# A change to a kernel

A Trainium2 kernel in raw Bass. Each change is traced through the code before it is run; then its result is given, and at the end why.

## The inputs

From the reference program:

~~~python
kernel_name = 'mk_seq_preln_d1_jaxref_r8_be46c2'
~~~

The reference program's inputs, by name, type and shape:

~~~text
L0_attn_x: float32 [16, 256, 128]
L0_attn_ln1_g: float32 [128]
L0_attn_ln1_b: float32 [128]
L0_attn_Wk: float32 [128, 128]
L0_attn_Wv: float32 [128, 128]
L0_attn_Wr: float32 [128, 128]
L0_attn_Wo: float32 [128, 128]
L0_attn_time_decay: float32 [128]
L0_attn_time_first: float32 [128]
L0_attn_mix_k: float32 [128]
L0_attn_mix_v: float32 [128]
L0_attn_mix_r: float32 [128]
L0_attn_ln2_g: float32 [128]
L0_attn_ln2_b: float32 [128]
L0_attn_Wfk: float32 [128, 512]
L0_attn_Wfv: float32 [512, 128]
L0_attn_Wfr: float32 [128, 128]
L0_ffn_w12: float32 [8, 512, 128]
L0_ffn_w3: float32 [8, 128, 256]
L0_ffn_gate_w: float32 [8, 128]
~~~

## The kernel

This version passes the check below. Parts that the changes do not touch are left out, as marked.

~~~python
import concourse.bass as bass
from concourse import mybir
from concourse.alu_op_type import AluOpType as ALU
from contextlib import ExitStack
F32 = mybir.dt.float32
I32 = mybir.dt.int32
U32 = mybir.dt.uint32
ACT = mybir.ActivationFunctionType
B, L, D = 16, 256, 128
P = 128
TOKENS = B * L
TILES = TOKENS // P
TPC = 4
CT = TPC * P
BPC = CT // L
CHUNKS = TILES // TPC
FFN = 4 * D
FB = FFN // P
E, H = 8, 256
LN_EPS = 1e-5
WKV_EPS = 1e-8
VEC = {n: i for i, n in enumerate(
    ["ln1_g", "ln1_b", "mix_k", "mix_v", "mix_r", "ln2_g", "ln2_b", "time_decay", "time_first"])}
WOFF = {}
# ... lines 25 to 28 left out
WCOLS = _at
TOPK = 2
ROW = D + 2
REGION = TOKENS + P
SLOTS = TOKENS * TOPK // P + E
IDLE = E
RESULTS = TOKENS * TOPK
BUFS = 8
NOWHERE = 2 * RESULTS
def build(nc, x_in, w_in, v_in, w12_in, w3_in, out):
    ctx = ExitStack()
    with ctx:
        def sb(name, shape, dt=F32):
            return ctx.enter_context(nc.sbuf_tensor(name, shape, dt))
        def bank(name):
            return ctx.enter_context(nc.psum_tensor(name, [P, CT], F32))
        def sem(name):
            return ctx.enter_context(nc.semaphore(name))
        x_all = sb("x_all", [P, TILES, D])
        w_sb = sb("w_sb", [P, WCOLS])
        vec = sb("vec", [P, len(VEC)])
        ident = sb("ident", [P, P])
        decay = sb("decay", [P, CT])
        ew = sb("ew", [P, 2])
        neg_half = sb("neg_half", [P, 2 * TPC])
        st1 = sb("st1", [P, TPC, 6]); mv1 = sb("mv1", [P, TPC, 2]); dm1 = sb("dm1", [P, TPC])
        st2 = sb("st2", [P, TPC, 6]); mv2 = sb("mv2", [P, TPC, 2]); dm2 = sb("dm2", [P, TPC])
        st3 = sb("st3", [P, TPC, 6]); mv3 = sb("mv3", [P, TPC, 2]); dm3 = sb("dm3", [P, TPC])
        var1 = sb("var1", [P, 2 * TPC]); rs1 = sb("rs1", [P, 2 * TPC])
        var2 = sb("var2", [P, TPC]); rs2 = sb("rs2", [P, TPC])
        var3 = sb("var3", [P, TPC]); rs3 = sb("rs3", [P, TPC])
        nm1 = sb("nm1", [P, 2, TPC]); nm2 = sb("nm2", [P, TPC]); held = sb("held", [P, 1]); held2 = sb("held2", [P, 1])
        z1 = sb("z1", [P, TPC, D]); y1 = sb("y1", [P, TPC, D])
        xn = sb("xn", [P, BPC, L + 1]); dif = sb("dif", [P, BPC, L])
        mixed = [sb(f"mixed_{n}", [P, BPC, L]) for n in "kvr"]
        ek = sb("ek", [P, BPC, L]); ekv = sb("ekv", [P, CT])
        tr = sb("tr", [P, CT]); num = sb("num", [P, CT]); den = sb("den", [P, CT])
        rden = sb("rden", [P, CT]); gated = sb("gated", [P, CT]); rw = sb("rw", [P, CT])
        x2 = sb("x2", [P, TPC, D]); z2 = sb("z2", [P, TPC, D])
        yn = sb("yn", [P, BPC, L + 1]); ysum = sb("ysum", [P, BPC, L])
        trr = sb("trr", [P, CT]); hr = sb("hr", [P, FB, CT]); kk = sb("kk", [P, FB, CT])
        ffn = sb("ffn", [P, CT]); x3 = sb("x3", [P, TPC, D]); xm = sb("xm", [P, TPC, D]); xmT = sb("xmT", [P, CT])
# ... lines 71 to 86 left out
        xg = [sb(f"xg{n}", [P, ROW]) for n in range(BUFS)]
        xgT = [sb(f"xgT{n}", [P, P]) for n in range(2)]
# ... lines 89 to 93 left out
        rows_d = nc.dram_tensor("rows_d", [E * REGION + IDLE * P, ROW], F32, kind="Internal").ap()
        res_d = nc.dram_tensor("res_d", [RESULTS, D], F32, kind="Internal").ap()
        p_tr = bank("p_tr"); p_k = bank("p_k"); p_v = bank("p_v"); p_r = bank("p_r")
        p_tok = bank("p_tok"); p_h = [bank("p_h0"), bank("p_h1")]; p_f = bank("p_f")
        names = """x_first x_second x_rest weights_in vecs_in zeroed ident_ready halves ew_ready ew2_ready decay_ready
        ln1_stats ln1_halves ln1_sums ln1_sq ln1_mean ln1_moments ln1_var ln1_rstd z1_ready nm1_ready nm2_ready y1_ready z1_T xn_ready dif_ready
        mixed_ready kvr_done k_done v_done exp_done gate_r ekv_ready num_ready den_ready den_eps rden_ready gated_ready rw_ready
        wo_done x2_ready res_ready ln2_stats ln2_halves ln2_sums ln2_sq ln2_mean ln2_moments ln2_var ln2_rstd z2_ready z2_T yn_ready ysum_ready
        rr_done trr_ready fk_done relu_done kk_ready fv_done ffn_ready x3_ready
        ln3_stats ln3_halves ln3_sums ln3_sq ln3_mean x3_kept ln3_moments ln3_var ln3_rstd xm_ready xm_T xmT_ready scores_done stored
        pads consts scores_in picking both_ready gap_ready egap_ready
        esum_ready prob1 prob2 chunk_seen_ready seen_ready rank_done spot_ready spots_ready pos_ready rows_copied ids_in
        dispatched idle_filled pad_filled total_done total_int table_steps table_w table_row act_held act_held2 w12_in w3_in
# ... lines 107 to 109 left out
        S = {n: sem(n) for n in names}
        def W(n):
            a, b = WOFF[n]
            return w_sb[:, a:b]
        def V(n):
            return vec[:, VEC[n]:VEC[n] + 1]
        def after(eng, name, count):
            if isinstance(count, int) and count <= 0:
                return
            eng.wait_ge(S[name], count)
        def tiles_of(c):
            return bass.ds(c * TPC, TPC)
        block = ctx.enter_context(nc.Block())
        def pipeline(eng, steps, count=CHUNKS, unroll=1, held=1):
            lags = [lag for _, lag in steps]
            first, last = min(lags), count - 1 + max(lags)
            lo, hi = max(lags) + held, count - 1 + min(lags)
            hi -= (hi + 1 - lo) % unroll
            def turn(i, known):
                for step, lag in steps:
                    if not isinstance(i, int) or 0 <= i - lag < count:
                        step(i - lag, (known - lag) % unroll)
            for i in range(first, lo):
                turn(i, i)
            with eng.Fori(lo, hi + 2 - unroll, unroll) as i:
                for u in range(unroll):
                    turn(i + u, lo + u)
            for i in range(hi + 1, last + 1):
                turn(i, i)
        def after_loaded(eng, s, u):
            eng.wait_ge(S[f"xg_loaded{u}"], 16 // BUFS * (s - u) + 16)
        @block.sync
        def _(sp):
            sp.dma_start(x_all[:, 0:TPC, :], x_in[:, 0:TPC, :]).then_inc(S["x_first"], 16)
            sp.dma_start(x_all[:, TPC:2 * TPC, :], x_in[:, TPC:2 * TPC, :]).then_inc(S["x_second"], 16)
            sp.dma_start(x_all[:, 2 * TPC:, :], x_in[:, 2 * TPC:, :]).then_inc(S["x_rest"], 16)
            def keep(c, _):
                after(sp, "x3_ready", c + 1)
                sp.dma_start(x_all[:, tiles_of(c), :], x3[:, :, :]).then_inc(S["x3_kept"], 16)
            pipeline(sp, [(keep, 0)])
            sp.wait_ge(S["total_int"], 1)
            sp.wait_ge(S["pads"], 3)
            for e in range(E):
                n = sp.value_load(total_i[0:1, e:e + 1], min_val=0, max_val=TOKENS)
                sp.dma_start(rows_d[bass.ds(n + e * REGION, P), :], pad[:, :]).then_inc(S["pad_filled"], 16)
            sp.wait_ge(S["pad_filled"], 16 * E)
            sp.wait_ge(S["idle_filled"], 16)
            sp.wait_ge(S["dispatched"], 16 * TILES * TOPK)
            sp.wait_ge(S["table_row"], 1)
            def load(s, u):
                row = sp.value_load(slot_row[0:1, bass.ds(s, 1)], min_val=0, max_val=E * REGION + (IDLE - 1) * P)
                after(sp, f"scattered{u}", 16 // BUFS * (s - u))
                sp.dma_start(xg[u][:, :], rows_d[bass.ds(row, P), :]).then_inc(S[f"xg_loaded{u}"], 16)
            pipeline(sp, [(load, 0)], SLOTS, BUFS, BUFS)
            for u in range(BUFS):
                sp.wait_ge(S[f"scattered{u}"], 16 * SLOTS // BUFS)
            res_v = res_d.rearrange("(p t k) d -> p t k d", p=P, k=TOPK)
            for c in range(CHUNKS):
                sp.dma_start(o_all[:, c * TPC:(c + 1) * TPC, :, :], res_v[:, c * TPC:(c + 1) * TPC, :, :])\
                    .then_inc(S[f"o_in{c}"], 16)
        @block.gpsimd
        def _(pool):
# ... lines 172 to 196 left out
            def ln1_power(c, _):
# ... lines 198 to 200 left out
                pool.tensor_tensor(rs1[:, :], var1[:, :], neg_half[:, :], ALU.pow).then_inc(S["ln1_rstd"], 1)
                after(pool, "ln1_rstd", c + 1)
                pool.tensor_tensor(nm1[:, :, :], rs1[:, :].rearrange("p (k t) -> p k t", k=2),
                                   mv1[:, :, 0:1].rearrange("p t o -> p o t").to_broadcast([P, 2, TPC]), ALU.mult)\
                    .then_inc(S["nm1_ready"], 1)
            def difference(c, _):
                after(pool, "xn_ready", c + 1)
                after(pool, "mixed_ready", c)
                pool.tensor_tensor(dif[:, :, :], xn[:, :, 1:L + 1], xn[:, :, 0:L], ALU.subtract)\
                    .then_inc(S["dif_ready"], 1)
            def ln2_power(c, _):
                after(pool, "ln2_var", c + 1)
                after(pool, "z2_ready", c)
                pool.tensor_tensor(rs2[:, :], var2[:, :], neg_half[:, 0:TPC], ALU.pow).then_inc(S["ln2_rstd"], 1)
                after(pool, "ln2_rstd", c + 1)
                pool.tensor_tensor(nm2[:, :], rs2[:, :], mv2[:, :, 0], ALU.mult).then_inc(S["nm2_ready"], 1)
            def add_residual(c, _):
                after(pool, "x2_ready", c + 1)
                pool.tensor_tensor(x_all[:, tiles_of(c), :], x_all[:, tiles_of(c), :], x2[:, :, :], ALU.add)\
                    .then_inc(S["res_ready"], 1)
            def shift_sum(c, _):
                after(pool, "yn_ready", c + 1)
                after(pool, "fk_done", FB * c)
                pool.tensor_tensor(ysum[:, :, :], yn[:, :, 1:L + 1], yn[:, :, 0:L], ALU.add)\
                    .then_inc(S["ysum_ready"], 1)
# ... lines 226 to 228 left out
                pool.tensor_tensor(rs3[:, :], var3[:, :], neg_half[:, 0:TPC], ALU.pow).then_inc(S["ln3_rstd"], 1)
            def dispatch(c, tiles):
                if 0 in tiles:
                    after(pool, "rows_copied", c + 1)
                    after(pool, "ids_in", c + 1)
                    after(pool, "prob2", c + 1)
                    after(pool, "pos_ready", c + 1)
                for t in tiles:
                    for k in range(TOPK):
                        pool.indirect_dma_start(
                            out=rows_d[:, :], out_offset=bass.IndirectOffsetOnAxis(ap=pos[:, k, t:t + 1], axis=0),
                            in_=rows[:, t, k, :], in_offset=None, bounds_check=c + E * REGION, oob_is_err=False)\
                            .then_inc(S["dispatched"], 16)
            pipeline(pool, [(shift_sum, 1), (ln1_power, -1), (lambda c, _: dispatch(c, [0, 1]), 3), (difference, -1),
                            (lambda c, _: dispatch(c, [2, 3]), 3), (ln3_power, 1), (ln2_power, 0), (add_residual, 0)])
            def scatter(s, u):
                after(pool, "yo_ready", s + 1)
                pool.indirect_dma_start(
                    out=res_d[:, :], out_offset=bass.IndirectOffsetOnAxis(ap=xg[u][:, D:D + 1].bitcast(U32), axis=0),
                    in_=yo[u][:, :], in_offset=None, bounds_check=s + RESULTS, oob_is_err=False)\
                    .then_inc(S[f"scattered{u}"], 16)
            pipeline(pool, [(scatter, 0)], SLOTS, BUFS, BUFS)
        @block.scalar
        def _(act):
# ... lines 253 to 263 left out
            act.wait_ge(S["zeroed"], 2)
            def normed_x(c, _):
                after(act, "z1_T", c + 1)
                after(act, "mixed_ready", c)
                act.activation(xn[:, :, 1:L + 1], p_tr[:, :].rearrange("p (b l) -> p b l", b=BPC), ACT.Identity,
                               bias=V("ln1_b"), scale=V("ln1_g")).then_inc(S["xn_ready"], 1)
            def first_apply(c, _):
                after(act, "nm1_ready", c + 1)
                after(act, "z1_T", c)
                after(act, "act_held", c)
                act.activation(held[:, :], V("mix_k"), ACT.Copy).then_inc(S["act_held"], 1)
                for t in range(TPC):
                    xt = x_all[:, bass.ds(c * TPC + t, 1), :].rearrange("p o d -> p (o d)")
                    last = act.activation(z1[:, t, :], xt, ACT.Identity, scale=rs1[:, TPC + t:TPC + t + 1], bias=nm1[:, 1, t:t + 1])
                last.then_inc(S["z1_ready"], 1)
# ... lines 279 to 292 left out
            def exps(c, _):
                after(act, "k_done", c + 1)
                after(act, "den_ready", c)
                pk = p_k[:, :].rearrange("p (b l) -> p b l", b=BPC)
                act.activation(ek[:, :, 0:1], pk[:, :, 0:1], ACT.Exp, bias=V("time_first"))
                act.activation(ek[:, :, 1:L], pk[:, :, 1:L], ACT.Exp).then_inc(S["exp_done"], 1)
                after(act, "kvr_done", c + 1)
                after(act, "gated_ready", c)
                act.activation(tr[:, :], p_r[:, :], ACT.Tanh, scale=0.5).then_inc(S["gate_r"], 1)
            def normed_y(c, _):
                after(act, "z2_T", c + 1)
                after(act, "ysum_ready", c)
                after(act, "rr_done", c)
                act.activation(yn[:, :, 1:L + 1], p_tr[:, :].rearrange("p (b l) -> p b l", b=BPC), ACT.Identity,
                               bias=V("ln2_b"), scale=V("ln2_g")).then_inc(S["yn_ready"], 1)
            def relus(c, _):
                after(act, "rr_done", c + 1)
                after(act, "ffn_ready", c)
                act.activation(trr[:, :], p_tok[:, :], ACT.Tanh, scale=0.5).then_inc(S["trr_ready"], 1)
                after(act, "kk_ready", FB * c)
                after(act, "fv_done", c)
                for f in range(FB + 1):
                    if f < FB:
                        after(act, "fk_done", FB * c + f + 1)
                        act.activation(hr[:, f, :], p_h[f % 2][:, :], ACT.Relu, scale=0.5).then_inc(S["relu_done"], 1)
                    if f > 0:
                        after(act, "relu_done", FB * c + f)
                        act.activation(kk[:, f - 1, :], hr[:, f - 1, :], ACT.Square).then_inc(S["kk_ready"], 1)
            def normed_m(c, _):
                after(act, "xm_T", c + 1)
                after(act, "scores_done", c)
                act.activation(xmT[:, :], p_tr[:, :], ACT.Copy).then_inc(S["xmT_ready"], 1)
# ... lines 325 to 329 left out
            def gap_exp(c, _):
                after(act, "gap_ready", c + 1)
                after(act, "prob2", c)
                act.activation(egap[:, :], gap[:, :], ACT.Exp).then_inc(S["egap_ready"], 1)
            pipeline(act, [(exps, 0), (normed_m, 2), (first_apply, -1), (gap_exp, 2), (relus, 1), (normed_x, -1), (first_norm, -1),
                           (copy_rows, 2), (second_apply, 0), (normed_y, 0)])
            def turned_rows(s, u):
                after(act, "xg_T", s + 1)
                after(act, "up_done", s - 1)
                act.activation(xgT[u][:, :], p_tr[:, u * P:(u + 1) * P], ACT.Copy).then_inc(S["xgT_ready"], 1)
            def tanh(s, u):
                after(act, "up_done", s + 1)
                after(act, "gate_h_ready", s - 1)
# ... lines 343 to 345 left out
                after(act, "down_done", s - 1)
                act.activation(hidT[u][:, :, :], p_k[:, 0:2 * P].rearrange("p (j m) -> p j m", j=2), ACT.Copy)\
                    .then_inc(S["hidT_ready"], 1)
            pipeline(act, [(tanh, 0), (turned_hidden, 1), (turned_rows, -1)], SLOTS, 2, 4)
            for c in range(CHUNKS):
                act.wait_ge(S["o_add2"], c + 1)
                act.dma_start(out[:, c * TPC:(c + 1) * TPC, :], x_all[:, c * TPC:(c + 1) * TPC, :]).then_inc(S["stored"], 16)
            act.wait_ge(S["stored"], 16 * CHUNKS)
        @block.tensor
        def _(pe):
            pe.wait_ge(S["ident_ready"], 1)
            pe.wait_ge(S["weights_in"], 16)
            pe.wait_ge(S["consts"], 8)
            def turn_tiles(src, done):
                for t in range(TPC):
                    mm = pe.transpose(p_tr[:, t * P:(t + 1) * P], src[:, t, :], ident[:, :])
                mm.then_inc(S[done], 1)
            def turn_x(c, _):
                after(pe, "z1_ready", c + 1)
                after(pe, "xmT_ready", c - 2)
                after(pe, "yn_ready", c - 1)
                turn_tiles(z1, "z1_T")
            def kvr(c, _):
                after(pe, "mixed_ready", c + 1)
                after(pe, "exp_done", c)
                pe.matmul(p_k[:, :], W("Wk"), mixed[0][:, :, :].rearrange("p b l -> p (b l)"), start=True, stop=True)\
                    .then_inc(S["k_done"], 1)
                after(pe, "ekv_ready", c)
                pe.matmul(p_v[:, :], W("Wv"), mixed[1][:, :, :].rearrange("p b l -> p (b l)"), start=True, stop=True)\
                    .then_inc(S["v_done"], 1)
                after(pe, "gate_r", c)
                after(pe, "spot_ready", c - 2)
                pe.matmul(p_r[:, :], W("Wr"), mixed[2][:, :, :].rearrange("p b l -> p (b l)"), start=True, stop=True)\
                    .then_inc(S["kvr_done"], 1)
            def attn_out(c, _):
                after(pe, "rw_ready", c + 1)
                after(pe, "trr_ready", c)
                for t in range(TPC):
                    mm = pe.matmul(p_tok[:, t * P:(t + 1) * P], rw[:, t * P:(t + 1) * P], W("Wo"),
                                   start=True, stop=True)
                mm.then_inc(S["wo_done"], 1)
            def turn_y(c, _):
                after(pe, "z2_ready", c + 1)
                after(pe, "xn_ready", c + 2 if not isinstance(c, int) else min(c + 2, CHUNKS))
                turn_tiles(z2, "z2_T")
            def ffn_in(c, _):
                after(pe, "yn_ready", c + 1)
                after(pe, "x2_ready", c + 1)
                for t in range(TPC):
                    tile = yn[:, t // 2, 1 + (t % 2) * P:1 + (t % 2 + 1) * P]
                    mm = pe.matmul(p_tok[:, t * P:(t + 1) * P], tile, W("Wfr"), start=True, stop=True)
                mm.then_inc(S["rr_done"], 1)
                after(pe, "ysum_ready", c + 1)
                for f in range(FB):
                    after(pe, "relu_done", FB * c + f - 1)
                    pe.matmul(p_h[f % 2][:, :], W("Wfk")[:, f * P:(f + 1) * P],
                              ysum[:, :, :].rearrange("p b l -> p (b l)"), start=True, stop=True)\
                        .then_inc(S["fk_done"], 1)
            def ffn_out(c, _):
                after(pe, "kk_ready", FB * (c + 1))
                after(pe, "ffn_ready", c)
                for t in range(TPC):
                    for f in range(FB):
                        mm = pe.matmul(p_f[:, t * P:(t + 1) * P], kk[:, f, t * P:(t + 1) * P],
                                       W("Wfv")[:, f * P:(f + 1) * P], start=(f == 0), stop=(f == FB - 1))
                mm.then_inc(S["fv_done"], 1)
            def turn_m(c, _):
                after(pe, "xm_ready", c + 1)
                after(pe, "yn_ready", c + 2 if not isinstance(c, int) else min(c + 2, CHUNKS))
                turn_tiles(xm, "xm_T")
# ... lines 416 to 421 left out
            def ranks(c, _):
# ... lines 423 to 429 left out
                              start=False, stop=False)
                pe.matmul(r, ones[:, :], seen[:, :].rearrange("p (o e) -> p o e", o=1).to_broadcast([P, TPC, E]),
                          start=False, stop=True).then_inc(S["rank_done"], 1)
            pipeline(pe, [(kvr, 0), (turn_m, 2), (scores, 2), (ffn_in, 1), (turn_x, -1), (ranks, 2), (ffn_out, 1), (attn_out, 0), (turn_y, 0)])
            pe.wait_ge(S["seen_ready"], CHUNKS + 1)
            pe.wait_ge(S["spot_ready"], CHUNKS)
            pe.matmul(p_r[:, 0:E], ones[:, :], seen[:, :], start=True, stop=True).then_inc(S["total_done"], 1)
# ... lines 437 to 439 left out
            def turn_rows(s, u):
                after_loaded(pe, s, u)
                after(pe, "xgT_ready", s - 1)
                pe.transpose(p_tr[:, (u % 2) * P:(u % 2 + 1) * P], xg[u][:, 0:D], ident[:, :]).then_inc(S["xg_T"], 1)
            def up(s, u):
                w = pe.value_load(slot_w[0:1, bass.ds(s, 1)], min_val=0, max_val=E - 1)
                after(pe, "xgT_ready", s + 1)
# ... lines 447 to 461 left out
                    mm = pe.matmul(p_y[:, 0:D], hidT[u % 2][:, j, :], w3_sb[:, bass.ds(w * (2 * D) + j * D, D)],
                                   start=(j == 0), stop=(j == 1))
                mm.then_inc(S["down_done"], 1)
            pipeline(pe, [(up, 0), (down, 2), (turn_hidden, 1), (turn_rows, -1)], SLOTS, BUFS, BUFS)
        @block.vector
        def _(dve):
            dve.wait_ge(S["ew2_ready"], 1)
# ... lines 469 to 472 left out
            dve.wait_ge(S["decay_ready"], 2)
            dve.memset(seen[:, :], 0.0).then_inc(S["seen_ready"], 1)
            dve.wait_ge(S["consts"], 8)
            def moments(src, st, mv, dm, which, c):
                for t in range(TPC):
                    last = dve.bn_stats(st[:, t, :], src(t))
                last.then_inc(S[which + "_stats"], 1)
                after(dve, which + "_stats", c + 1)
                dve.tensor_tensor(dm[:, :], st[:, :, 1], st[:, :, 4], ALU.subtract).then_inc(S[which + "_halves"], 1)
                dve.tensor_tensor(mv[:, :, :], st[:, :, 1:3], st[:, :, 4:6], ALU.add).then_inc(S[which + "_sums"], 1)
                after(dve, which + "_halves", c + 1)
                dve.tensor_tensor(dm[:, :], dm[:, :], dm[:, :], ALU.mult).then_inc(S[which + "_sq"], 1)
                after(dve, which + "_sums", c + 1)
                dve.tensor_scalar(mv[:, :, 0], mv[:, :, 0], -0.5, None, ALU.mult).then_inc(S[which + "_mean"], 1)
                after(dve, which + "_sq", c + 1)
                dve.scalar_tensor_tensor(out=mv[:, :, 1], in0=dm[:, :], scalar=D / 4, in1=mv[:, :, 1],
                                         op0=ALU.mult, op1=ALU.add).then_inc(S[which + "_moments"], 1)
                after(dve, which + "_moments", c + 1)
            def ln1(c, _):
                if isinstance(c, int) and c < 2:
                    dve.wait_ge(S["x_first" if c == 0 else "x_second"], 16)
                else:
                    dve.wait_ge(S["x_rest"], 16)
                moments(lambda t: x_all[:, bass.ds(c * TPC + t, 1), :].rearrange("p o d -> p (o d)"), st1, mv1, dm1, "ln1", c)
                v = mv1[:, :, 1]
                dve.tensor_scalar(var1[:, 0:TPC], v, 1.0 / D, LN_EPS, ALU.mult, ALU.add)
                dve.tensor_scalar(var1[:, TPC:], v, (1.0 + LN_EPS) / D, LN_EPS * LN_EPS, ALU.mult, ALU.add)\
                    .then_inc(S["ln1_var"], 1)
            def mixes(c, _):
                after(dve, "dif_ready", c + 1)
                after(dve, "kvr_done", c)
                for n, m in enumerate(["mix_k", "mix_v", "mix_r"]):
                    last = dve.scalar_tensor_tensor(out=mixed[n][:, :, :], in0=dif[:, :, :], scalar=V(m),
                                                    in1=xn[:, :, 0:L], op0=ALU.mult, op1=ALU.add)
                last.then_inc(S["mixed_ready"], 1)
            def wkv(c, _):
                after(dve, "exp_done", c + 1)
                after(dve, "v_done", c + 1)
                ekf = ek[:, :, :].rearrange("p b l -> p (b l)")
                dve.tensor_tensor(ekv[:, :], ekf, p_v[:, :], ALU.mult).then_inc(S["ekv_ready"], 1)
                dve.tensor_tensor_scan(den[:, :], decay[:, :], ekf, 0.0, ALU.mult, ALU.add).then_inc(S["den_ready"], 1)
                after(dve, "den_ready", c + 1)
                dve.tensor_scalar(den[:, :], den[:, :], WKV_EPS, None, ALU.add).then_inc(S["den_eps"], 1)
                after(dve, "ekv_ready", c + 1)
                dve.tensor_tensor_scan(num[:, :], decay[:, :], ekv[:, :], 0.0, ALU.mult, ALU.add)\
                    .then_inc(S["num_ready"], 1)
                after(dve, "den_eps", c + 1)
                dve.reciprocal(rden[:, :], den[:, :]).then_inc(S["rden_ready"], 1)
                after(dve, "gate_r", c + 1)
                after(dve, "num_ready", c + 1)
                dve.scalar_tensor_tensor(out=gated[:, :], in0=tr[:, :], scalar=1.0, in1=num[:, :],
                                         op0=ALU.add, op1=ALU.mult).then_inc(S["gated_ready"], 1)
                after(dve, "gated_ready", c + 1)
                after(dve, "rden_ready", c + 1)
                after(dve, "wo_done", c)
                dve.tensor_tensor(rw[:, :], gated[:, :], rden[:, :], ALU.mult).then_inc(S["rw_ready"], 1)
            def ln2(c, _):
# ... lines 530 to 533 left out
                                         scalar=0.5, in1=y1[:, :, :], op0=ALU.mult, op1=ALU.add)\
                    .then_inc(S["x2_ready"], 1)
                after(dve, "x2_ready", c + 1)
                moments(lambda t: x2[:, t, :], st2, mv2, dm2, "ln2", c)
                dve.tensor_scalar(var2[:, :], mv2[:, :, 1], 1.0 / D, LN_EPS, ALU.mult, ALU.add).then_inc(S["ln2_var"], 1)
            def ln3(c, _):
                after(dve, "fv_done", c + 1)
                after(dve, "trr_ready", c + 1)
                dve.scalar_tensor_tensor(out=ffn[:, :], in0=trr[:, :], scalar=1.0, in1=p_f[:, :],
                                         op0=ALU.add, op1=ALU.mult).then_inc(S["ffn_ready"], 1)
                after(dve, "ffn_ready", c + 1)
                after(dve, "res_ready", c + 1)
                after(dve, "x3_kept", 16 * c)
                dve.scalar_tensor_tensor(out=x3[:, :, :], in0=ffn[:, :].rearrange("p (t d) -> p t d", t=TPC),
                                         scalar=0.5, in1=x_all[:, tiles_of(c), :], op0=ALU.mult, op1=ALU.add)\
                    .then_inc(S["x3_ready"], 1)
                after(dve, "x3_ready", c + 1)
                moments(lambda t: x3[:, t, :], st3, mv3, dm3, "ln3", c)
                dve.tensor_scalar(var3[:, :], mv3[:, :, 1], 1.0 / D, LN_EPS, ALU.mult, ALU.add).then_inc(S["ln3_var"], 1)
            def ln3_apply(c, _):
                after(dve, "ln3_rstd", c + 1)
                after(dve, "xm_T", c)
                after(dve, "rows_copied", c)
                for t in range(TPC):
                    last = dve.tensor_scalar(xm[:, t, :], x3[:, t, :], mv3[:, t, 0:1], rs3[:, t:t + 1],
                                             ALU.add, ALU.mult)
                last.then_inc(S["xm_ready"], 1)
            def flat(ap, o):
                return ap.rearrange("p (t o) -> p t o", o=1).to_broadcast([P, TPC, E])
            PICKS = 11
# ... lines 564 to 606 left out
                with nc.allow_low_precision(reason="whole numbers under 2**24, summed in float32"):
                    dve.tensor_reduce(pos[:, :, :], spots[:, :, :, :], mybir.AxisListType.X, ALU.add)\
                        .then_inc(S["pos_ready"], 1)
            pipeline(dve, [(ln1, -1), (pick, 2), (wkv, 0), (place, 2), (ln3, 1), (ln2, 0), (ln3_apply, 1), (mixes, -1)])
            steps_made = [0]
            def link(ins):
                steps_made[0] += 1
                ins.then_inc(S["table_steps"], 1)
                dve.wait_ge(S["table_steps"], steps_made[0])
# ... lines 616 to 655 left out
def kernel(**inputs):
# ... lines 657 to 671 left out
    args = [nc.dram_tensor(k, v.shape, F32, kind="ExternalInput").ap() for k, v in arrays.items()]
    args.append(nc.dram_tensor("out", [P, TILES, D], F32, kind="ExternalOutput").ap())
# ... lines 674 to 677 left out
~~~

## The check

Each version is built for the chip and then run in the instruction-level simulator with its race detector on. The run must end, and the outputs must be finite and agree with the reference within bounds. A version can fail by a data race, a semaphore race, a deadlock, NaN or inf, wrong values, a read of memory that it has not written, or a refusal by the build. The simulator fills memory that was never written with NaN and refuses most reads of bytes that still belong to an earlier tile.

## Change 1, to the kernel above

~~~diff
--- before.py
+++ after.py
@@ -51,16 +51,16 @@
         decay = sb("decay", [P, CT])
         ew = sb("ew", [P, 2])
         neg_half = sb("neg_half", [P, 2 * TPC])
-        st1 = sb("st1", [P, TPC, 6]); mv1 = sb("mv1", [P, TPC, 2]); dm1 = sb("dm1", [P, TPC])
-        st2 = sb("st2", [P, TPC, 6]); mv2 = sb("mv2", [P, TPC, 2]); dm2 = sb("dm2", [P, TPC])
-        st3 = sb("st3", [P, TPC, 6]); mv3 = sb("mv3", [P, TPC, 2]); dm3 = sb("dm3", [P, TPC])
+        st1 = sb("st1", [P, TPC, 6]); mv1 = sb("mv1", [P, TPC, 2]); neg1 = sb("neg1", [P, TPC])
+        st2 = sb("st2", [P, TPC, 6]); mv2 = sb("mv2", [P, TPC, 2]); neg2 = sb("neg2", [P, TPC])
+        st3 = sb("st3", [P, TPC, 6]); mv3 = sb("mv3", [P, TPC, 2]); taken = sb("taken", [P, 3])
         var1 = sb("var1", [P, 2 * TPC]); rs1 = sb("rs1", [P, 2 * TPC])
         var2 = sb("var2", [P, TPC]); rs2 = sb("rs2", [P, TPC])
         var3 = sb("var3", [P, TPC]); rs3 = sb("rs3", [P, TPC])
         nm1 = sb("nm1", [P, 2, TPC]); nm2 = sb("nm2", [P, TPC]); held = sb("held", [P, 1]); held2 = sb("held2", [P, 1])
         z1 = sb("z1", [P, TPC, D]); y1 = sb("y1", [P, TPC, D])
-        xn = sb("xn", [P, BPC, L + 1]); dif = sb("dif", [P, BPC, L])
-        mixed = [sb(f"mixed_{n}", [P, BPC, L]) for n in "kvr"]
+        xn = sb("xn", [P, BPC, L + 1])
+        rest_mix = sb("rest_mix", [P, 3]); w_mix = sb("w_mix", [P, 3, 2, D]); wfv_half = sb("wfv_half", [P, FFN])
         ek = sb("ek", [P, BPC, L]); ekv = sb("ekv", [P, CT])
         tr = sb("tr", [P, CT]); num = sb("num", [P, CT]); den = sb("den", [P, CT])
         rden = sb("rden", [P, CT]); gated = sb("gated", [P, CT]); rw = sb("rw", [P, CT])
@@ -96,11 +96,11 @@
         p_tr = bank("p_tr"); p_k = bank("p_k"); p_v = bank("p_v"); p_r = bank("p_r")
         p_tok = bank("p_tok"); p_h = [bank("p_h0"), bank("p_h1")]; p_f = bank("p_f")
         names = """x_first x_second x_rest weights_in vecs_in zeroed ident_ready halves ew_ready ew2_ready decay_ready
-        ln1_stats ln1_halves ln1_sums ln1_sq ln1_mean ln1_moments ln1_var ln1_rstd z1_ready nm1_ready nm2_ready y1_ready z1_T xn_ready dif_ready
-        mixed_ready kvr_done k_done v_done exp_done gate_r ekv_ready num_ready den_ready den_eps rden_ready gated_ready rw_ready
-        wo_done x2_ready res_ready ln2_stats ln2_halves ln2_sums ln2_sq ln2_mean ln2_moments ln2_var ln2_rstd z2_ready z2_T yn_ready ysum_ready
-        rr_done trr_ready fk_done relu_done kk_ready fv_done ffn_ready x3_ready
-        ln3_stats ln3_halves ln3_sums ln3_sq ln3_mean x3_kept ln3_moments ln3_var ln3_rstd xm_ready xm_T xmT_ready scores_done stored
+        ln1_stats ln1_moments ln1_var ln1_rstd z1_ready nm1_ready nm2_ready y1_ready z1_T xn_ready
+        kvr_done k_done v_done exp_done gate_r ekv_ready num_ready den_ready den_eps rden_ready gated_ready rw_ready
+        wo_done x2_ready res_ready ln2_stats ln2_moments ln2_var ln2_rstd z2_ready z2_T yn_ready ysum_ready
+        rr_done trr_ready fk_done relu_done kk_ready fv_done ffn_ready x3_ready mix_rest_ready w_mixed
+        ln3_stats x3_kept ln3_moments ln3_var ln3_rstd xm_ready xm_T xmT_ready scores_done stored
         pads consts scores_in picking both_ready gap_ready egap_ready
         esum_ready prob1 prob2 chunk_seen_ready seen_ready rank_done spot_ready spots_ready pos_ready rows_copied ids_in
         dispatched idle_filled pad_filled total_done total_int table_steps table_w table_row act_held act_held2 w12_in w3_in
@@ -201,23 +201,25 @@
                 pool.tensor_tensor(rs1[:, :], var1[:, :], neg_half[:, :], ALU.pow).then_inc(S["ln1_rstd"], 1)
                 after(pool, "ln1_rstd", c + 1)
                 pool.tensor_tensor(nm1[:, :, :], rs1[:, :].rearrange("p (k t) -> p k t", k=2),
-                                   mv1[:, :, 0:1].rearrange("p t o -> p o t").to_broadcast([P, 2, TPC]), ALU.mult)\
+                                   neg1[:, :].rearrange("p (o t) -> p o t", o=1).to_broadcast([P, 2, TPC]), ALU.mult)\
                     .then_inc(S["nm1_ready"], 1)
-            def difference(c, _):
-                after(pool, "xn_ready", c + 1)
-                after(pool, "mixed_ready", c)
-                pool.tensor_tensor(dif[:, :, :], xn[:, :, 1:L + 1], xn[:, :, 0:L], ALU.subtract)\
-                    .then_inc(S["dif_ready"], 1)
             def ln2_power(c, _):
                 after(pool, "ln2_var", c + 1)
                 after(pool, "z2_ready", c)
                 pool.tensor_tensor(rs2[:, :], var2[:, :], neg_half[:, 0:TPC], ALU.pow).then_inc(S["ln2_rstd"], 1)
                 after(pool, "ln2_rstd", c + 1)
-                pool.tensor_tensor(nm2[:, :], rs2[:, :], mv2[:, :, 0], ALU.mult).then_inc(S["nm2_ready"], 1)
+                pool.tensor_tensor(nm2[:, :], rs2[:, :], neg2[:, :], ALU.mult).then_inc(S["nm2_ready"], 1)
             def add_residual(c, _):
                 after(pool, "x2_ready", c + 1)
                 pool.tensor_tensor(x_all[:, tiles_of(c), :], x_all[:, tiles_of(c), :], x2[:, :, :], ALU.add)\
                     .then_inc(S["res_ready"], 1)
+            def add_ffn(c, _):
+                after(pool, "ffn_ready", c + 1)
+                after(pool, "res_ready", c + 1)
+                after(pool, "x3_kept", 16 * c)
+                after(pool, "xm_ready", c)
+                pool.tensor_tensor(x3[:, :, :], ffn[:, :].rearrange("p (t d) -> p t d", t=TPC),
+                                   x_all[:, tiles_of(c), :], ALU.add).then_inc(S["x3_ready"], 1)
             def shift_sum(c, _):
                 after(pool, "yn_ready", c + 1)
                 after(pool, "fk_done", FB * c)
@@ -239,8 +241,7 @@
                             out=rows_d[:, :], out_offset=bass.IndirectOffsetOnAxis(ap=pos[:, k, t:t + 1], axis=0),
                             in_=rows[:, t, k, :], in_offset=None, bounds_check=c + E * REGION, oob_is_err=False)\
                             .then_inc(S["dispatched"], 16)
-            pipeline(pool, [(shift_sum, 1), (ln1_power, -1), (lambda c, _: dispatch(c, [0, 1]), 3), (difference, -1),
-                            (lambda c, _: dispatch(c, [2, 3]), 3), (ln3_power, 1), (ln2_power, 0), (add_residual, 0)])
+            pipeline(pool, [(shift_sum, 1), (ln1_power, -1), (lambda c, _: dispatch(c, [0, 1]), 3), (lambda c, _: dispatch(c, [2, 3]), 3), (add_ffn, 1), (ln3_power, 1), (ln2_power, 0), (add_residual, 0)])
             def scatter(s, u):
                 after(pool, "yo_ready", s + 1)
                 pool.indirect_dma_start(
@@ -264,7 +265,7 @@
             act.wait_ge(S["zeroed"], 2)
             def normed_x(c, _):
                 after(act, "z1_T", c + 1)
-                after(act, "mixed_ready", c)
+                after(act, "kvr_done", c)
                 act.activation(xn[:, :, 1:L + 1], p_tr[:, :].rearrange("p (b l) -> p b l", b=BPC), ACT.Identity,
                                bias=V("ln1_b"), scale=V("ln1_g")).then_inc(S["xn_ready"], 1)
             def first_apply(c, _):
@@ -296,6 +297,7 @@
                 pk = p_k[:, :].rearrange("p (b l) -> p b l", b=BPC)
                 act.activation(ek[:, :, 0:1], pk[:, :, 0:1], ACT.Exp, bias=V("time_first"))
                 act.activation(ek[:, :, 1:L], pk[:, :, 1:L], ACT.Exp).then_inc(S["exp_done"], 1)
+            def tanh_r(c, _):
                 after(act, "kvr_done", c + 1)
                 after(act, "gated_ready", c)
                 act.activation(tr[:, :], p_r[:, :], ACT.Tanh, scale=0.5).then_inc(S["gate_r"], 1)
@@ -305,19 +307,21 @@
                 after(act, "rr_done", c)
                 act.activation(yn[:, :, 1:L + 1], p_tr[:, :].rearrange("p (b l) -> p b l", b=BPC), ACT.Identity,
                                bias=V("ln2_b"), scale=V("ln2_g")).then_inc(S["yn_ready"], 1)
-            def relus(c, _):
+            def gate_y(c, _):
                 after(act, "rr_done", c + 1)
                 after(act, "ffn_ready", c)
                 act.activation(trr[:, :], p_tok[:, :], ACT.Tanh, scale=0.5).then_inc(S["trr_ready"], 1)
-                after(act, "kk_ready", FB * c)
-                after(act, "fv_done", c)
-                for f in range(FB + 1):
-                    if f < FB:
-                        after(act, "fk_done", FB * c + f + 1)
-                        act.activation(hr[:, f, :], p_h[f % 2][:, :], ACT.Relu, scale=0.5).then_inc(S["relu_done"], 1)
-                    if f > 0:
-                        after(act, "relu_done", FB * c + f)
-                        act.activation(kk[:, f - 1, :], hr[:, f - 1, :], ACT.Square).then_inc(S["kk_ready"], 1)
+            def relu(f):
+                def step(c, _):
+                    after(act, "fv_done", c)
+                    after(act, "fk_done", FB * c + f + 1)
+                    act.activation(hr[:, f, :], p_h[f % 2][:, :], ACT.Relu, scale=0.5).then_inc(S["relu_done"], 1)
+                return step
+            def square(f):
+                def step(c, _):
+                    after(act, "relu_done", FB * c + f + 1)
+                    act.activation(kk[:, f, :], hr[:, f, :], ACT.Square).then_inc(S["kk_ready"], 1)
+                return step
             def normed_m(c, _):
                 after(act, "xm_T", c + 1)
                 after(act, "scores_done", c)
@@ -331,12 +335,11 @@
                 after(act, "gap_ready", c + 1)
                 after(act, "prob2", c)
                 act.activation(egap[:, :], gap[:, :], ACT.Exp).then_inc(S["egap_ready"], 1)
-            pipeline(act, [(exps, 0), (normed_m, 2), (first_apply, -1), (gap_exp, 2), (relus, 1), (normed_x, -1), (first_norm, -1),
-                           (copy_rows, 2), (second_apply, 0), (normed_y, 0)])
+            pipeline(act, [(exps, 0), (tanh_r, 0), (normed_m, 2), (first_apply, -1), (gap_exp, 2), (gate_y, 1), *[(q(f), 1) for f in range(FB) for q in (relu, square)], (normed_x, -1), (first_norm, -1), (copy_rows, 2), (second_apply, 0), (normed_y, 0)])
             def turned_rows(s, u):
                 after(act, "xg_T", s + 1)
                 after(act, "up_done", s - 1)
-                act.activation(xgT[u][:, :], p_tr[:, u * P:(u + 1) * P], ACT.Copy).then_inc(S["xgT_ready"], 1)
+                act.activation(xgT[u][:, :], (p_tr, p_tok)[u][:, 0:P], ACT.Copy).then_inc(S["xgT_ready"], 1)
             def tanh(s, u):
                 after(act, "up_done", s + 1)
                 after(act, "gate_h_ready", s - 1)
@@ -346,7 +349,7 @@
                 after(act, "down_done", s - 1)
                 act.activation(hidT[u][:, :, :], p_k[:, 0:2 * P].rearrange("p (j m) -> p j m", j=2), ACT.Copy)\
                     .then_inc(S["hidT_ready"], 1)
-            pipeline(act, [(tanh, 0), (turned_hidden, 1), (turned_rows, -1)], SLOTS, 2, 4)
+            pipeline(act, [(tanh, 0), (turned_hidden, 1), (turned_rows, -2)], SLOTS, 2, 4)
             for c in range(CHUNKS):
                 act.wait_ge(S["o_add2"], c + 1)
                 act.dma_start(out[:, c * TPC:(c + 1) * TPC, :], x_all[:, c * TPC:(c + 1) * TPC, :]).then_inc(S["stored"], 16)
@@ -356,6 +359,7 @@
             pe.wait_ge(S["ident_ready"], 1)
             pe.wait_ge(S["weights_in"], 16)
             pe.wait_ge(S["consts"], 8)
+            pe.wait_ge(S["w_mixed"], 4)
             def turn_tiles(src, done):
                 for t in range(TPC):
                     mm = pe.transpose(p_tr[:, t * P:(t + 1) * P], src[:, t, :], ident[:, :])
@@ -365,18 +369,18 @@
                 after(pe, "xmT_ready", c - 2)
                 after(pe, "yn_ready", c - 1)
                 turn_tiles(z1, "z1_T")
-            def kvr(c, _):
-                after(pe, "mixed_ready", c + 1)
-                after(pe, "exp_done", c)
-                pe.matmul(p_k[:, :], W("Wk"), mixed[0][:, :, :].rearrange("p b l -> p (b l)"), start=True, stop=True)\
-                    .then_inc(S["k_done"], 1)
-                after(pe, "ekv_ready", c)
-                pe.matmul(p_v[:, :], W("Wv"), mixed[1][:, :, :].rearrange("p b l -> p (b l)"), start=True, stop=True)\
-                    .then_inc(S["v_done"], 1)
-                after(pe, "gate_r", c)
-                after(pe, "spot_ready", c - 2)
-                pe.matmul(p_r[:, :], W("Wr"), mixed[2][:, :, :].rearrange("p b l -> p (b l)"), start=True, stop=True)\
-                    .then_inc(S["kvr_done"], 1)
+            def project(n, p_out, done, guards):
+                def step(c, _):
+                    after(pe, "xn_ready", c + 1)
+                    for name, count in guards(c):
+                        after(pe, name, count)
+                    o = p_out[:, :].rearrange("p (b l) -> p b l", b=BPC)
+                    pe.matmul(o, w_mix[:, n, 0, :], xn[:, :, 1:L + 1], start=True, stop=False)
+                    pe.matmul(o, w_mix[:, n, 1, :], xn[:, :, 0:L], start=False, stop=True).then_inc(S[done], 1)
+                return step
+            k_in = project(0, p_k, "k_done", lambda c: [("exp_done", c)])
+            v_in = project(1, p_v, "v_done", lambda c: [("ekv_ready", c)])
+            r_in = project(2, p_r, "kvr_done", lambda c: [("gate_r", c)] + [("spot_ready", c - 2)])
             def attn_out(c, _):
                 after(pe, "rw_ready", c + 1)
                 after(pe, "trr_ready", c)
@@ -388,26 +392,28 @@
                 after(pe, "z2_ready", c + 1)
                 after(pe, "xn_ready", c + 2 if not isinstance(c, int) else min(c + 2, CHUNKS))
                 turn_tiles(z2, "z2_T")
-            def ffn_in(c, _):
+            def gate_in(c, _):
                 after(pe, "yn_ready", c + 1)
                 after(pe, "x2_ready", c + 1)
                 for t in range(TPC):
                     tile = yn[:, t // 2, 1 + (t % 2) * P:1 + (t % 2 + 1) * P]
                     mm = pe.matmul(p_tok[:, t * P:(t + 1) * P], tile, W("Wfr"), start=True, stop=True)
                 mm.then_inc(S["rr_done"], 1)
-                after(pe, "ysum_ready", c + 1)
-                for f in range(FB):
+            def ffn_in(f):
+                def step(c, _):
+                    after(pe, "ysum_ready", c + 1)
                     after(pe, "relu_done", FB * c + f - 1)
                     pe.matmul(p_h[f % 2][:, :], W("Wfk")[:, f * P:(f + 1) * P],
                               ysum[:, :, :].rearrange("p b l -> p (b l)"), start=True, stop=True)\
                         .then_inc(S["fk_done"], 1)
+                return step
             def ffn_out(c, _):
                 after(pe, "kk_ready", FB * (c + 1))
                 after(pe, "ffn_ready", c)
                 for t in range(TPC):
                     for f in range(FB):
                         mm = pe.matmul(p_f[:, t * P:(t + 1) * P], kk[:, f, t * P:(t + 1) * P],
-                                       W("Wfv")[:, f * P:(f + 1) * P], start=(f == 0), stop=(f == FB - 1))
+                                       wfv_half[:, f * P:(f + 1) * P], start=(f == 0), stop=(f == FB - 1))
                 mm.then_inc(S["fv_done"], 1)
             def turn_m(c, _):
                 after(pe, "xm_ready", c + 1)
@@ -430,7 +436,7 @@
                               start=False, stop=False)
                 pe.matmul(r, ones[:, :], seen[:, :].rearrange("p (o e) -> p o e", o=1).to_broadcast([P, TPC, E]),
                           start=False, stop=True).then_inc(S["rank_done"], 1)
-            pipeline(pe, [(kvr, 0), (turn_m, 2), (scores, 2), (ffn_in, 1), (turn_x, -1), (ranks, 2), (ffn_out, 1), (attn_out, 0), (turn_y, 0)])
+            pipeline(pe, [(k_in, 0), (v_in, 0), (r_in, 0), (turn_m, 2), (scores, 2), (gate_in, 1), *[(ffn_in(f), 1) for f in range(FB)], (turn_x, -1), (ranks, 2), (ffn_out, 1), (attn_out, 0), (turn_y, 0)])
             pe.wait_ge(S["seen_ready"], CHUNKS + 1)
             pe.wait_ge(S["spot_ready"], CHUNKS)
             pe.matmul(p_r[:, 0:E], ones[:, :], seen[:, :], start=True, stop=True).then_inc(S["total_done"], 1)
@@ -440,7 +446,7 @@
             def turn_rows(s, u):
                 after_loaded(pe, s, u)
                 after(pe, "xgT_ready", s - 1)
-                pe.transpose(p_tr[:, (u % 2) * P:(u % 2 + 1) * P], xg[u][:, 0:D], ident[:, :]).then_inc(S["xg_T"], 1)
+                pe.transpose((p_tr, p_tok)[u % 2][:, 0:P], xg[u][:, 0:D], ident[:, :]).then_inc(S["xg_T"], 1)
             def up(s, u):
                 w = pe.value_load(slot_w[0:1, bass.ds(s, 1)], min_val=0, max_val=E - 1)
                 after(pe, "xgT_ready", s + 1)
@@ -462,7 +468,7 @@
                     mm = pe.matmul(p_y[:, 0:D], hidT[u % 2][:, j, :], w3_sb[:, bass.ds(w * (2 * D) + j * D, D)],
                                    start=(j == 0), stop=(j == 1))
                 mm.then_inc(S["down_done"], 1)
-            pipeline(pe, [(up, 0), (down, 2), (turn_hidden, 1), (turn_rows, -1)], SLOTS, BUFS, BUFS)
+            pipeline(pe, [(up, 0), (down, 2), (turn_hidden, 1), (turn_rows, -2)], SLOTS, BUFS, BUFS)
         @block.vector
         def _(dve):
             dve.wait_ge(S["ew2_ready"], 1)
@@ -473,39 +479,38 @@
             dve.wait_ge(S["decay_ready"], 2)
             dve.memset(seen[:, :], 0.0).then_inc(S["seen_ready"], 1)
             dve.wait_ge(S["consts"], 8)
-            def moments(src, st, mv, dm, which, c):
+            dve.wait_ge(S["vecs_in"], 16)
+            mix = vec[:, VEC["mix_k"]:VEC["mix_k"] + 3]
+            dve.tensor_scalar(rest_mix[:, :], mix, -1.0, 1.0, ALU.mult, ALU.add).then_inc(S["mix_rest_ready"], 1)
+            dve.wait_ge(S["mix_rest_ready"], 1)
+            dve.wait_ge(S["weights_in"], 16)
+            for n, w in enumerate(["Wk", "Wv", "Wr"]):
+                dve.tensor_scalar(w_mix[:, n, 0, :], W(w), mix[:, n:n + 1], None, ALU.mult)
+                dve.tensor_scalar(w_mix[:, n, 1, :], W(w), rest_mix[:, n:n + 1], None, ALU.mult).then_inc(S["w_mixed"], 1)
+            dve.tensor_scalar(wfv_half[:, :], W("Wfv"), 0.5, None, ALU.mult).then_inc(S["w_mixed"], 1)
+            def moments(src, st, mv, which, c):
                 for t in range(TPC):
                     last = dve.bn_stats(st[:, t, :], src(t))
                 last.then_inc(S[which + "_stats"], 1)
                 after(dve, which + "_stats", c + 1)
-                dve.tensor_tensor(dm[:, :], st[:, :, 1], st[:, :, 4], ALU.subtract).then_inc(S[which + "_halves"], 1)
-                dve.tensor_tensor(mv[:, :, :], st[:, :, 1:3], st[:, :, 4:6], ALU.add).then_inc(S[which + "_sums"], 1)
-                after(dve, which + "_halves", c + 1)
-                dve.tensor_tensor(dm[:, :], dm[:, :], dm[:, :], ALU.mult).then_inc(S[which + "_sq"], 1)
-                after(dve, which + "_sums", c + 1)
-                dve.tensor_scalar(mv[:, :, 0], mv[:, :, 0], -0.5, None, ALU.mult).then_inc(S[which + "_mean"], 1)
-                after(dve, which + "_sq", c + 1)
-                dve.scalar_tensor_tensor(out=mv[:, :, 1], in0=dm[:, :], scalar=D / 4, in1=mv[:, :, 1],
-                                         op0=ALU.mult, op1=ALU.add).then_inc(S[which + "_moments"], 1)
+                w = int(which[2]) - 1
+                dve.tensor_copy(taken[:, w:w + 1], st[:, TPC - 1, 0:1])
+                for t in range(TPC):
+                    last = dve.bn_aggr(mv[:, t, :], st[:, t, :])
+                last.then_inc(S[which + "_moments"], 1)
                 after(dve, which + "_moments", c + 1)
             def ln1(c, _):
                 if isinstance(c, int) and c < 2:
                     dve.wait_ge(S["x_first" if c == 0 else "x_second"], 16)
                 else:
                     dve.wait_ge(S["x_rest"], 16)
-                moments(lambda t: x_all[:, bass.ds(c * TPC + t, 1), :].rearrange("p o d -> p (o d)"), st1, mv1, dm1, "ln1", c)
-                v = mv1[:, :, 1]
-                dve.tensor_scalar(var1[:, 0:TPC], v, 1.0 / D, LN_EPS, ALU.mult, ALU.add)
-                dve.tensor_scalar(var1[:, TPC:], v, (1.0 + LN_EPS) / D, LN_EPS * LN_EPS, ALU.mult, ALU.add)\
+                moments(lambda t: x_all[:, bass.ds(c * TPC + t, 1), :].rearrange("p o d -> p (o d)"), st1, mv1, "ln1", c)
+                after(dve, "nm1_ready", c)
+                dve.tensor_scalar(neg1[:, :], mv1[:, :, 0], -1.0, None, ALU.mult)
+                dve.tensor_scalar(var1[:, 0:TPC], mv1[:, :, 1], LN_EPS, None, ALU.add)
+                dve.tensor_scalar(var1[:, TPC:], mv1[:, :, 1], 1.0 + LN_EPS, LN_EPS * LN_EPS, ALU.mult, ALU.add)\
                     .then_inc(S["ln1_var"], 1)
-            def mixes(c, _):
-                after(dve, "dif_ready", c + 1)
-                after(dve, "kvr_done", c)
-                for n, m in enumerate(["mix_k", "mix_v", "mix_r"]):
-                    last = dve.scalar_tensor_tensor(out=mixed[n][:, :, :], in0=dif[:, :, :], scalar=V(m),
-                                                    in1=xn[:, :, 0:L], op0=ALU.mult, op1=ALU.add)
-                last.then_inc(S["mixed_ready"], 1)
-            def wkv(c, _):
+            def wkv_sums(c, _):
                 after(dve, "exp_done", c + 1)
                 after(dve, "v_done", c + 1)
                 ekf = ek[:, :, :].rearrange("p b l -> p (b l)")
@@ -516,8 +521,10 @@
                 after(dve, "ekv_ready", c + 1)
                 dve.tensor_tensor_scan(num[:, :], decay[:, :], ekv[:, :], 0.0, ALU.mult, ALU.add)\
                     .then_inc(S["num_ready"], 1)
+            def invert(c, _):
                 after(dve, "den_eps", c + 1)
                 dve.reciprocal(rden[:, :], den[:, :]).then_inc(S["rden_ready"], 1)
+            def receptance(c, _):
                 after(dve, "gate_r", c + 1)
                 after(dve, "num_ready", c + 1)
                 dve.scalar_tensor_tensor(out=gated[:, :], in0=tr[:, :], scalar=1.0, in1=num[:, :],
@@ -534,29 +541,28 @@
                                          scalar=0.5, in1=y1[:, :, :], op0=ALU.mult, op1=ALU.add)\
                     .then_inc(S["x2_ready"], 1)
                 after(dve, "x2_ready", c + 1)
-                moments(lambda t: x2[:, t, :], st2, mv2, dm2, "ln2", c)
-                dve.tensor_scalar(var2[:, :], mv2[:, :, 1], 1.0 / D, LN_EPS, ALU.mult, ALU.add).then_inc(S["ln2_var"], 1)
-            def ln3(c, _):
+                moments(lambda t: x2[:, t, :], st2, mv2, "ln2", c)
+                after(dve, "nm2_ready", c)
+                dve.tensor_scalar(neg2[:, :], mv2[:, :, 0], -1.0, None, ALU.mult)
+                dve.tensor_scalar(var2[:, :], mv2[:, :, 1], LN_EPS, None, ALU.add).then_inc(S["ln2_var"], 1)
+            def gated_ffn(c, _):
                 after(dve, "fv_done", c + 1)
                 after(dve, "trr_ready", c + 1)
+                after(dve, "x3_ready", c)
                 dve.scalar_tensor_tensor(out=ffn[:, :], in0=trr[:, :], scalar=1.0, in1=p_f[:, :],
                                          op0=ALU.add, op1=ALU.mult).then_inc(S["ffn_ready"], 1)
-                after(dve, "ffn_ready", c + 1)
-                after(dve, "res_ready", c + 1)
-                after(dve, "x3_kept", 16 * c)
-                dve.scalar_tensor_tensor(out=x3[:, :, :], in0=ffn[:, :].rearrange("p (t d) -> p t d", t=TPC),
-                                         scalar=0.5, in1=x_all[:, tiles_of(c), :], op0=ALU.mult, op1=ALU.add)\
-                    .then_inc(S["x3_ready"], 1)
+            def ln3(c, _):
                 after(dve, "x3_ready", c + 1)
-                moments(lambda t: x3[:, t, :], st3, mv3, dm3, "ln3", c)
-                dve.tensor_scalar(var3[:, :], mv3[:, :, 1], 1.0 / D, LN_EPS, ALU.mult, ALU.add).then_inc(S["ln3_var"], 1)
+                moments(lambda t: x3[:, t, :], st3, mv3, "ln3", c)
+                after(dve, "ln3_rstd", c)
+                dve.tensor_scalar(var3[:, :], mv3[:, :, 1], LN_EPS, None, ALU.add).then_inc(S["ln3_var"], 1)
             def ln3_apply(c, _):
                 after(dve, "ln3_rstd", c + 1)
                 after(dve, "xm_T", c)
                 after(dve, "rows_copied", c)
                 for t in range(TPC):
                     last = dve.tensor_scalar(xm[:, t, :], x3[:, t, :], mv3[:, t, 0:1], rs3[:, t:t + 1],
-                                             ALU.add, ALU.mult)
+                                             ALU.subtract, ALU.mult)
                 last.then_inc(S["xm_ready"], 1)
             def flat(ap, o):
                 return ap.rearrange("p (t o) -> p t o", o=1).to_broadcast([P, TPC, E])
@@ -607,7 +613,7 @@
                 with nc.allow_low_precision(reason="whole numbers under 2**24, summed in float32"):
                     dve.tensor_reduce(pos[:, :, :], spots[:, :, :, :], mybir.AxisListType.X, ALU.add)\
                         .then_inc(S["pos_ready"], 1)
-            pipeline(dve, [(ln1, -1), (pick, 2), (wkv, 0), (place, 2), (ln3, 1), (ln2, 0), (ln3_apply, 1), (mixes, -1)])
+            pipeline(dve, [(ln1, -1), (pick, 2), (wkv_sums, 0), (invert, 0), (receptance, 0), (place, 2), (gated_ffn, 1), (ln3, 1), (ln2, 0), (ln3_apply, 1)])
             steps_made = [0]
             def link(ins):
                 steps_made[0] += 1
~~~

### Trace

1. The diff, hunk by hunk.
   - Buffers: `dm1..dm3`, `dif` and `mixed` go. `neg1`, `neg2`, `taken`, `rest_mix`, `w_mix` [P,3,2,128] and `wfv_half` [P,512] arrive.
   - Names: the halves, sums, sq and mean semaphores, `dif_ready` and `mixed_ready` go. `mix_rest_ready` and `w_mixed` arrive.
   - Pool: `nm1`/`nm2` read `neg1`/`neg2`, `difference` goes, `add_ffn` writes `x3`.
   - ACT: `normed_x` waits on `kvr_done`; `exps` and `relus` are split; `turned_rows` reads `p_tr` or `p_tok` at lag -2.
   - PE: waits `w_mixed` 4; `project` accumulates two matmuls per bank; `ffn_in` is split; `ffn_out` uses `wfv_half`; `turn_rows` writes `p_tr`/`p_tok` at lag -2.
   - DVE: a prologue scales weights; `moments` uses `bn_aggr`; `mixes` goes; `wkv` is split; `gated_ffn` is split from `ln3`; `ln3_apply` subtracts.

2. Space. Removed: `dif` 2 KiB and `mixed` 6 KiB per partition. Added: 3 KiB + 2 KiB and a few small tiles. Use falls, and semaphores fall too.

3. Algebra of the mix. Old: `dif*mix + xn[0:L]` = mix·cur + (1-mix)·prev, with mix per partition, which is the contraction axis. New: `w_mix[:, n, 0, :]` = W·mix meets `xn[:, :, 1:L + 1]`, and `w_mix[:, n, 1, :]` = W·(1-mix) meets `xn[:, :, 0:L]`. VEC puts mix_k, mix_v, mix_r at 2, 3, 4, so `mix[:, n:n+1]` pairs with Wk, Wv, Wr. The sum is the same.

4. Are the new weights written before PE reads them? DVE waits `vecs_in` 16, then `mix_rest_ready` 1, then `weights_in` 16. `w_mixed` rises three times in the loop and once after `wfv_half`: 4. PE waits 4. The uncounted first product of each pair precedes its counted neighbour on DVE, a strict FIFO engine by the Trainium skill's TensorE page. No PE instruction is needed by the printed part of this prologue, so there is no cycle in it.

5. Accumulation. Each output is 2·256 = 512 fp32, one bank. The first matmul has `start=True, stop=False`, the second `start=False, stop=True`, adjacent on PE with no other start in that bank between them. The Trainium skill's PSUM page says the first clears the bank's bits and the next adds. Guards: p_k by `exp_done` c, p_v by `ekv_ready` c, p_r by `gate_r` c and `spot_ready` c-2, as formerly.

6. Does `xn` get overwritten while PE still reads it? `normed_x(c)` waits `kvr_done` ≥ c, which is r_in(c-1). The TensorE page states that matmuls complete in program order, so k_in and v_in of c-1 are finished. For c=0 nothing is awaited. PE now reads column 0 as well: ACT waits `zeroed` 2 before any `xn_ready`, so the ordering carries to PE through that semaphore; the zeroing lines are left out.

7. Moments. The old code formed -mean as -0.5·(m_even+m_odd), and an M2 total later divided by D. `bn_aggr` on the same six fields gives mean and variance directly. `var1` = var + eps and var·(1+eps)+eps²; `neg1` = -mean; `ln3_apply` subtracts a positive mean. All signs agree.
   `bn_aggr` waits on `_stats`, its readers on `_moments`. `taken` reads one written count and nobody reads `taken`.

8. Could `neg1`, `var1` be overwritten early? ln1(c) waits `nm1_ready` ≥ c, so Pool's pow and product for c-1 are done. ln2 has `nm2_ready` c, ln3 has `ln3_rstd` c. Pool reads `neg1` after `ln1_var`, issued after the `neg1` write on DVE. The first waits of ln1_power and ln3_power are left out.

9. `x3` on Pool. `ffn` = (1+trr)·p_f with Wfv halved, so x3 = ffn + x_all keeps the 0.5. `add_ffn(c)` waits `ffn_ready` c+1, `res_ready` c+1, `x3_kept` 16c, `xm_ready` c: the DMA and ln3_apply readers of chunk c-1 are done. Operands are all SBUF, legal for Pool. `ffn` reuse is held by `after(dve, "x3_ready", c)`. keep(c) overwrites x_all only after `x3_ready` c+1. keep(c) cannot overlap keep(c-1) on `x3_kept`, since x3(c) needs 16c.

10. Does the DVE to Pool to DVE loop deadlock? Turn i=4.
    - DVE: ln1(5), pick(2), wkv steps(4), place(2), gated_ffn(3), ln3(3), ln2(4), ln3_apply(3).
    - Pool: shift_sum(3), ln1_power(5), dispatch(1), add_ffn(3), ln3_power(3), ln2_power(4), add_residual(4).
    - gated_ffn(3) needs `fv_done` 4, from ffn_out(3) in PE turn 4, which needs ACT's squares of 3, placed before normed_x(5).
    - add_ffn(3) needs only that, add_residual(3) from Pool's turn 3, keep(2) and ln3_apply(2). Earlier Pool steps need ln1(5), first in DVE's turn, and chunk-1 placement from turn 3.
    - ln3(3) then proceeds, and ln2(4) feeds ln2_power(4).
    The first trips skip negative chunks; at i=8, chunk 7's add_ffn has add_residual(7) behind it. The chain is acyclic.

11. Removing mixes. kvr now needs `xn_ready` i+1 at PE turn i, produced by normed_x(i) at ACT turn i-1. normed_x(i+1) needs `kvr_done` i+1, from r_in(i), first in PE's turn i. That r_in needs `gate_r` i, from ACT's turn i-1. It advances.

12. Split relus. `hr` lost its `kk_ready` FB*c wait. `fv_done` ≥ c comes from ffn_out(c-1), which waited `kk_ready` FB·c, so every square of c-1 has read `hr`; the same wait frees `kk`. relu(1) needs `fk_done` 4c+2; ffn_in(1) needs `relu_done` 4c; ffn_in(2), reusing p_h0, needs 4c+1, which is relu(0). ffn_in(0) needs 4c-1, i.e. relu(2) of the chunk before. Banks are covered.

13. Expert loop, SLOTS=72. PE: lo=10, hi=69-(60 mod 8)=65, so the loop covers 10..65 and turn_rows reaches slot 67; the tail turns give 68..71. ACT: lo=5, hi=69-1=68, covering 5..68 in pairs, parity kept. Both sides pick the bank by slot parity.
    turn_rows(i+2) waits `xgT_ready` i+1, meaning row i has left that bank. turned_rows(i+2) waits `up_done` i+1, so xgT[i%2] is free. up(i) needs `xgT_ready` i+1, from ACT turn i-2.
    PE at turn i needs nothing from ACT's turn i before turn_rows(i+2) that the printed lines show. Loads run eight deep, so the extra lag fits.

14. Is `p_tok` free in that loop? Slots 0 and 1 have no `xgT_ready` wait, yet `xg_loaded` follows `dispatched` of all chunks, hence gate_y(7) and ln2(7), the last p_tok readers. Whether `p_y` or up's output aliases p_tok is in left-out lines; no printed line shows it.

15. Weighing. No printed line yields a fault. The riskiest new access is Pool's write of `x3`, closed by `after(pool, "xm_ready", c)` with `x3_kept` 16c; next is p_tok as a second transpose bank, held by `after(pe, "xgT_ready", s - 1)`. The forecast is a pass, with residual doubt on the unseen bank choices and unseen waits.

Verdict before the run: it passes the check (chance of passing: 83 in 100).

### Result

The version passed the check.

## Why change 1 passed

A near version failed with a data race:

~~~text
PsumBankConflict: PSUM bank conflict (core 0): PE WRITE(p_tr) and the earlier Activation READ(p_tr) both use PSUM bank 0, partitions 0-31, and nothing orders them: the earlier instruction is Activation instruction #256 and engine PE is only synchronized with Activation instructions through #255.
Prior Instruction I-1337 : ACT Activation wait:S[xg_T]>=1 out=[dt.float32@xgT0_set:[[128, 128], [1, 128]]] in=[dt.float32@p_tr_set:[[512, 128], [1, 128]], 0, 1, 0] func=ActivationFunctionType.Copy  update:S[xgT_ready]++1
[cut]
~~~

From that version to this one:

~~~diff
--- before.py
+++ after.py
@@ -340,5 +340,5 @@
                 after(act, "xg_T", s + 1)
                 after(act, "up_done", s - 1)
-                act.activation(xgT[u][:, :], p_tr[:, u * P:(u + 1) * P], ACT.Copy).then_inc(S["xgT_ready"], 1)
+                act.activation(xgT[u][:, :], (p_tr, p_tok)[u][:, 0:P], ACT.Copy).then_inc(S["xgT_ready"], 1)
             def tanh(s, u):
                 after(act, "up_done", s + 1)
@@ -447,5 +447,5 @@
                 after_loaded(pe, s, u)
                 after(pe, "xgT_ready", s - 1)
-                pe.transpose(p_tr[:, (u % 2) * P:(u % 2 + 1) * P], xg[u][:, 0:D], ident[:, :]).then_inc(S["xg_T"], 1)
+                pe.transpose((p_tr, p_tok)[u % 2][:, 0:P], xg[u][:, 0:D], ident[:, :]).then_inc(S["xg_T"], 1)
             def up(s, u):
                 w = pe.value_load(slot_w[0:1, bass.ds(s, 1)], min_val=0, max_val=E - 1)
~~~

The easiest place to break is the move of the row transposes from lag -1 to -2. Before the change, `up(s, u)` waited `after(pe, "xgT_ready", s + 1)` ahead of the next slot's transpose, so ACT had finished every earlier read of `p_tr`. At lag -2, `turn_rows(i+2)` is preceded only by waits for `xgT_ready` i+1, and ACT may still be reading row i+1.

The line that keeps this right is `pe.transpose((p_tr, p_tok)[u % 2][:, 0:P], ...)`, with the matching read in `turned_rows`. Neighbouring slots now use different banks. The same bank returns two slots later, and `after(pe, "xgT_ready", s - 1)` then says that its row has been copied out.

The near version kept both rows in disjoint columns of `p_tr`. Its message shows ACT reading `p_tr` into `xgT0` after `S[xg_T]>=1`, which is slot 0. The PE write is likely slot 1's transpose, whose count of 0 makes `after` return without a wait.

The rule comes from the message and agrees with the Trainium skill's PSUM page: two engines on one bank and quadrant collide even at disjoint columns.

On a chip. No chip run of this version is shown, and a pass in the simulator leaves that open.

The trace in hindsight. The forecast was right. Step 13 decided it: it pairs bank parity with `xgT_ready` i+1, and its loop bounds 10..65 and 5..68 recount correctly. It never says that disjoint columns of one bank would have collided at this lag, so the need for the second bank goes unstated, and step 15 ranks `x3` above it.

Step 11 is false in "r_in(i), first in PE's turn i": the list starts `(k_in, 0), (v_in, 0), (r_in, 0)`, so it is third. The chain still advances.

Steps 8 and 14 lean on left-out lines: the first waits of `ln1_power` and `ln3_power`, the `p_tok` read in `ln2`, and the outputs of `up` and `down`. The pass settles those doubts for the simulator only.

To carry over. When a producer step is moved one slot earlier in a software pipeline, check which wait in a neighbouring step used to cover the other half of a shared PSUM bank. Disjoint columns do not separate two engines there.
